# Final update matmul for node block 5 moved ahead of the misfit check, with filler matmuls added to the TensorE tail

A Trainium2 kernel in raw Bass, reviewed for correctness before it was run.

## The reference

~~~python
import numpy as np
import jax
import jax.numpy as jnp
def _softmax(x, axis=-1):
    return jax.nn.softmax(x, axis=axis)
def _gelu(x):
    return jax.nn.gelu(x, approximate=True)
def _silu(x):
    return jax.nn.silu(x)
def _sigmoid(x):
    return jax.nn.sigmoid(x)
def _layernorm(x, axis=-1, eps=1e-05):
    m = jnp.mean(x, axis=axis, keepdims=True)
    v = jnp.var(x, axis=axis, keepdims=True)
    return (x - m) / jnp.sqrt(v + eps)
def _scatter_add(tgt, idx, src, axis=0):
    return tgt.at[idx].add(src)
def _segment_sum(src, seg, n):
    return jax.ops.segment_sum(src, seg, n)
kernel_name = 'mk_gnn_preln_d1_gnn_r8_afa90a'
def setup_inputs(seed: int=0):
    np.random.seed(seed)
    _w = jnp.asarray
    def _rec_inputs():
        import jax
        import jax.numpy as jnp
        _gk = jax.random.key(seed)
        x = -0.0005121 + 1.001 * jax.random.normal(jax.random.fold_in(_gk, 1), (6250, 64), jnp.float32)
        _s = jax.random.randint(jax.random.fold_in(_gk, 2), (100000,), 0, 6250, jnp.int32)
        _d = jax.random.randint(jax.random.fold_in(_gk, 3), (100000,), 0, 6250, jnp.int32)
        _loop = jnp.arange(6250, dtype=jnp.int32)
        src = jnp.concatenate([_s, _d, _loop])
        dst = jnp.concatenate([_d, _s, _loop])
        _o = jnp.argsort(dst, stable=True)
        src = src[_o]
        dst = dst[_o]
        edge_attr_32 = -9.77346e-05 + 0.999888 * jax.random.normal(jax.random.fold_in(_gk, 12), (206250, 32), jnp.float32)
        return (x, src, dst, edge_attr_32)
    x, src, dst, edge_attr_32 = _rec_inputs()
    def _L0_gnn_setup():
        import jax, jax.numpy as jnp
        import numpy as np
        N_NODES = 6250
        N_EDGES = 200000
        NODE_DIM = 64
        EDGE_DIM = 32
        UNITS = 64
        def _glorot(key, shape):
            fan_in, fan_out = (shape[0], shape[1])
            lim = jnp.sqrt(6.0 / (fan_in + fan_out))
            return jax.random.uniform(key, shape, jnp.float32, -lim, lim)
        key = jax.random.key(seed)
        ks = jax.random.split(key, 16)
        msg_in = 2 * NODE_DIM + EDGE_DIM
        upd_in = NODE_DIM + UNITS
        return {'node_features': jax.random.normal(ks[0], (N_NODES, NODE_DIM), jnp.float32), 'edge_features': jax.random.normal(ks[1], (N_EDGES, EDGE_DIM), jnp.float32), 'senders': jax.random.randint(ks[2], (N_EDGES,), 0, N_NODES, jnp.int32), 'receivers': jnp.sort(jax.random.randint(ks[3], (N_EDGES,), 0, N_NODES, jnp.int32)), 'W1': _glorot(ks[4], (msg_in, UNITS)), 'b1': jnp.zeros((UNITS,), jnp.float32), 'W2': _glorot(ks[5], (UNITS, UNITS)), 'b2': jnp.zeros((UNITS,), jnp.float32), 'Wa1': _glorot(ks[6], (msg_in, UNITS)), 'ba1': jnp.zeros((UNITS,), jnp.float32), 'Wa2': _glorot(ks[7], (UNITS, 1)), 'ba2': jnp.zeros((1,), jnp.float32), 'Wu1': _glorot(ks[8], (upd_in, UNITS)), 'bu1': jnp.zeros((UNITS,), jnp.float32), 'Wu2': _glorot(ks[9], (UNITS, UNITS)), 'bu2': jnp.zeros((UNITS,), jnp.float32)}
    _L0_gnn_all = _L0_gnn_setup()
    _L0_gnn_in = {k: v for k, v in _L0_gnn_all.items() if k in ('W1', 'b1', 'W2', 'b2', 'Wa1', 'ba1', 'Wa2', 'ba2', 'Wu1', 'bu1', 'Wu2', 'bu2')}
    del _L0_gnn_all
    return {'x': x, 'src': src, 'dst': dst, 'edge_attr_32': edge_attr_32, 'L0_gnn_W1': _L0_gnn_in['W1'], 'L0_gnn_b1': _L0_gnn_in['b1'], 'L0_gnn_W2': _L0_gnn_in['W2'], 'L0_gnn_b2': _L0_gnn_in['b2'], 'L0_gnn_Wa1': _L0_gnn_in['Wa1'], 'L0_gnn_ba1': _L0_gnn_in['ba1'], 'L0_gnn_Wa2': _L0_gnn_in['Wa2'], 'L0_gnn_ba2': _L0_gnn_in['ba2'], 'L0_gnn_Wu1': _L0_gnn_in['Wu1'], 'L0_gnn_bu1': _L0_gnn_in['bu1'], 'L0_gnn_Wu2': _L0_gnn_in['Wu2'], 'L0_gnn_bu2': _L0_gnn_in['bu2']}
def reference(x, src, dst, edge_attr_32, L0_gnn_W1, L0_gnn_b1, L0_gnn_W2, L0_gnn_b2, L0_gnn_Wa1, L0_gnn_ba1, L0_gnn_Wa2, L0_gnn_ba2, L0_gnn_Wu1, L0_gnn_bu1, L0_gnn_Wu2, L0_gnn_bu2):
    import jax
    import jax.numpy as jnp
    def _L0_gnn_ref(node_features, edge_features, senders, receivers, W1, b1, W2, b2, Wa1, ba1, Wa2, ba2, Wu1, bu1, Wu2, bu2):
        import jax, jax.numpy as jnp
        import numpy as np
        N_NODES = 6250
        N_EDGES = 200000
        NODE_DIM = 64
        EDGE_DIM = 32
        UNITS = 64
        def _glorot(key, shape):
            fan_in, fan_out = (shape[0], shape[1])
            lim = jnp.sqrt(6.0 / (fan_in + fan_out))
            return jax.random.uniform(key, shape, jnp.float32, -lim, lim)
        act = jax.nn.swish
        msg_in = jnp.concatenate([node_features[senders], node_features[receivers], edge_features], axis=-1)
        messages = act(msg_in @ W1 + b1) @ W2 + b2
        att_logits = act(msg_in @ Wa1 + ba1) @ Wa2 + ba2
        att = jax.nn.softmax(att_logits, axis=0)
        messages = messages * att
        aggregated = jax.ops.segment_sum(messages, receivers, num_segments=node_features.shape[0])
        upd_in = jnp.concatenate([node_features, aggregated], axis=-1)
        return act(upd_in @ Wu1 + bu1) @ Wu2 + bu2
    h = jnp.maximum(_layernorm(x, axis=-1), 0.0)
    x = x + _L0_gnn_ref(h, edge_attr_32, src, dst, L0_gnn_W1, L0_gnn_b1, L0_gnn_W2, L0_gnn_b2, L0_gnn_Wa1, L0_gnn_ba1, L0_gnn_Wa2, L0_gnn_ba2, L0_gnn_Wu1, L0_gnn_bu1, L0_gnn_Wu2, L0_gnn_bu2)
    return x
_drawn_inputs = setup_inputs
def setup_inputs(seed=0):
    import zlib
    import numpy as np
    out = dict(_drawn_inputs(seed))
    spreads = {'L0_gnn_b1': (0.0, 2.0),
     'L0_gnn_b2': (0.0, 2.0),
     'L0_gnn_ba1': (0.0, 0.8),
     'L0_gnn_bu1': (0.0, 0.1),
     'L0_gnn_bu2': (0.0, 0.1)}
    factors = {'edge_attr_32': 8.0,
     'L0_gnn_W1': 8.0,
     'L0_gnn_W2': 8.0,
     'L0_gnn_Wa1': 8.0,
     'L0_gnn_Wa2': 8.0}
    for name, (base, spread) in spreads.items():
        noise = np.random.default_rng([zlib.crc32(name.encode()), seed]).standard_normal(out[name].shape)
        drawn = base * np.exp(spread * noise) if base else spread * noise
        out[name] = jnp.asarray(drawn.astype(out[name].dtype))
    for name, factor in factors.items():
        out[name] = (out[name] * factor).astype(out[name].dtype)
    return out
~~~

## The kernel before

This version passed the check below.

Parts that the change does not touch are left out, as marked.

~~~python
import concourse.bass as bass
from concourse import mybir
from contextlib import ExitStack
N_EDGES = 206250
EDGE_TILES = 20
F32 = mybir.dt.float32
I32 = mybir.dt.int32
ALU = mybir.AluOpType
ACT = mybir.ActivationFunctionType
AX = mybir.AxisListType
def build(nc, x, src, dst, dst_row, efT, W1, b1, W2, b2, Wa1, ba1, Wa2, ba2, Wu1, bu1, Wu2, bu2, out):
    N, D = x.shape
    DE, C = efT.shape
    U = W2.shape[0]
    E = N_EDGES
    P = 128
    H2 = 2 * U
    U1 = U + 1
    TG = EDGE_TILES
    GE = TG * P
    NG = -(-C // GE)
    LAST = NG - 1
    TQ = 4
    NQ = TG // TQ
    TL = (C - LAST * GE) // P
    DUP = C - E
    WIN = P - DE
    NT = -(-N // P)
    NP = NT * P
    LT = N - (NT - 1) * P
    NBT = 4
    NB = NT // NBT
    NPAIR = (NT + 1) // 2
    UT = 8
    UB = NT // UT
    RING = 6
    RUNS = 2
    SEGS = 2 * RUNS
    ACT_ODD = 6
# ... lines 40 to 42 left out
    PIECES = [(0, 4 * NBT), (4 * NBT, 8 * NBT), (8 * NBT, NT)]
    EPS = 1e-5
    LOW = -3.0e38
    p_tab = nc.dram_tensor("p_tab", (N, H2), F32).ap()
    q_tab = nc.dram_tensor("q_tab", (N, H2), F32).ap()
    ctx = ExitStack()
    with ctx:
        def sb(name, shape, dt=F32):
            return ctx.enter_context(nc.sbuf_tensor(name, shape, dt))
        def sem(name):
            return ctx.enter_context(nc.semaphore(name))
# ... lines 54 to 66 left out
        w2e = sb("w2e", [U1, U])
        wu1d = sb("wu1d", [P, P])
        wu1a = sb("wu1a", [U, U])
        wu2d = sb("wu2d", [P, P])
        bu1c = sb("bu1c", [P, 1])
        bu2b = sb("bu2b", [P, D])
        x_sb = sb("x_sb", [P, NT, D])
        hP = sb("hP", [P, NPAIR * P])
        stat = sb("stat", [P, 6, NT])
        first_i = sb("first_i", [1, NG], I32)
# ... lines 77 to 129 left out
        bank = [ctx.enter_context(nc.psum_tensor(f"bank{i}", [P, 512], F32)) for i in range(8)]
        ps_z = bank[0:NQ]
        ps_small = bank[5]
        ps_part = bank[6]
        ps_w = ps_small[:, 2 * P:2 * P + TG]
        w_run = ps_small[:, 3 * P:3 * P + 2 * TG].rearrange("p (k t) -> p k t", k=2)
# ... lines 136 to 221 left out
        def load_ef(eng, g, a, s):
            T = tiles(g)
            eng.dma_start(comb[WIN:P, a, 0:T * P], efT[:, bass.ds(g * GE, T * P)]).then_inc(s, 16)
        def load_dst_b(eng, g):
            T = tiles(g)
# ... lines 227 to 231 left out
        WS = 16 * (2 * 2 + 4 + 2 + 3 + 1 + 4)
        block = ctx.enter_context(nc.Block())
        @block.sync
        def _(sp):
# ... lines 236 to 262 left out
            for j in range(2):
                half = slice(j * D, (j + 1) * D)
                sp.dma_start(wu1d[half, half], Wu1[0:D, :]).then_inc(w_ld2, 16)
                sp.dma_start(wu2d[half, half], Wu2).then_inc(w_ld2, 16)
            def store_rows(tab, tab_t, b, i):
# ... lines 268 to 305 left out
        def _(pool):
# ... lines 307 to 311 left out
            nc.gpsimd.memset(xc[:, NT, :], 0.0).then_inc(blank, 1)
            nc.gpsimd.memset(wu1d[:], 0.0).then_inc(blank, 1)
            nc.gpsimd.memset(wu2d[:], 0.0).then_inc(blank, 1)
            nc.gpsimd.iota(iota[:], [[1, P]], base=0, channel_multiplier=0, allow_small_or_imprecise_dtypes=True).then_inc(const_ok, 1)
            nc.gpsimd.iota(row_no[:], [[0, 1]], base=0, channel_multiplier=-1, allow_small_or_imprecise_dtypes=True).then_inc(const_ok, 1)
            pool.wait_ge(zeroed, 3)
            nc.gpsimd.affine_select(out=ident[:], in_=ident[:], compare_op=ALU.not_equal, fill=1.0,
# ... lines 319 to 339 left out
            with pool.If(misfit == 1):
                nc.gpsimd.iota(tile0[:], [[P, NT]], base=0, channel_multiplier=0,
                               allow_small_or_imprecise_dtypes=True).then_inc(g_step, 1)
                def gather_all(g):
                    pool.wait_ge(g_start, g + 1)
# ... lines 345 to 359 left out
        def _(act):
# ... lines 361 to 377 left out
            def node_rows(b):
                act.wait_ge(hT_done, b + 1)
                n = (tiles_of(b) + 1) // 2 * P
                nc.scalar.activation(hP[:, 2 * b * P:2 * b * P + n], ps_hT[b % 2][:, 0:n], ACT.Relu).then_inc(h_ok, 1)
            def take_p(b):
                act.wait_ge(p_done, b + 1)
                wait(act, row_st[b % RING], written_before(b))
                for j in range(min(2 if b < ACT_ODD else 1, tiles_of(b))):
                    n = (tiles_of(b) + 1) // 2
                    nc.scalar.activation(rows[:, b % RING, j:tiles_of(b):2, :], ps_p[b % 2][j][:, 0:n * H2].rearrange("p (k u) -> p k u", u=H2),
                                         ACT.Copy).then_inc(p_act, 1)
            square(0)
            square(1)
            root(2, 0, PIECES[1][1])
            node_rows(0)
            for b in range(NB + 1):
                if b < NB:
                    node_rows(b + 1)
                take_p(b)
                if b == 1:
                    square(2)
                if b == 3:
                    root(3, *PIECES[2])
            HALF = [(0, 2 * TQ * P), (2 * TQ * P, TG * P)]
            def one_hot_abs(g, a, k):
                c0, c1 = HALF[k][0], min(HALF[k][1], tiles(g) * P)
                if k == 0:
                    act.wait_ge(dst_b_ld, 16 * (g + 1))
                    wait(act, z_done, (g - 1) * NQ)
                nc.scalar.activation(comb[0:WIN, a, c0:c1], dst_b[:, c0:c1], ACT.Abs, bias=row_of[0:WIN, bass.ds(g, 1)]).then_inc(abs_ok, 1)
            def one_hot_relu(g, a, k):
                c0, c1 = HALF[k][0], min(HALF[k][1], tiles(g) * P)
                act.wait_ge(abs_ok, 2 * g + k + 1)
                nc.scalar.activation(comb[0:WIN, a, c0:c1], comb[0:WIN, a, c0:c1], ACT.Relu, scale=-1.0, bias=ones[0:WIN, 0:1]).then_inc(comb_ok, 1)
            act.wait_ge(row_ok, 1)
            for g in range(2):
                for k in range(2):
                    one_hot_abs(g, g, k)
                    one_hot_relu(g, g, k)
            nc.scalar.activation(ref[:], ones[0:U1, 0:1].broadcast_to([U1, NP]), ACT.Copy, scale=LOW).then_inc(low_ok, 1)
            def weights(g, a):
                act.wait_ge(negm_ok, 4 * (g + 1))
                nm = neg_max[:, bass.ds(g, 1)]
                act.sem_inc(turn, 1)
                nc.scalar.activation(ps_w[:, 0:tiles(g)], lgb[:, 0:tiles(g)], ACT.Exp, bias=nm).then_inc(w_ok, 1)
                if not (isinstance(g, int) and g == 0):
                    nc.scalar.activation(fade[:, a:a + 1], neg_max[:, bass.ds(g - 1, 1)], ACT.Exp, scale=-1.0, bias=nm).then_inc(w_ok, 1)
                else:
                    nc.scalar.activation(fade[:, a:a + 1], row_no[:], ACT.Exp).then_inc(w_ok, 1)
            def group(g, a):
                nxt2 = following(g)[1]
                if is_last(g):
                    weights(g - 1, 1 - a)
                for q in range(tiles(g) // TQ):
                    act.wait_ge(z_ok, g * NQ + q + 1)
                    nc.scalar.activation(silu_rows(a, q), halves(ps_z[q][:]), ACT.Silu).then_inc(silu_ok, 1)
                    if q == 2:
                        if g > 0 and not is_last(g):
                            weights(g - 1, 1 - a)
                        if nxt2 is not None:
                            one_hot_abs(nxt2, a, 0)
                    if q == 3 and nxt2 is not None:
                        one_hot_relu(nxt2, a, 0)
                    if q == 4 and nxt2 is not None:
                        one_hot_abs(nxt2, a, 1)
                        one_hot_relu(nxt2, a, 1)
            groups(act, group)
            nc.scalar.activation(rz[:], ones[:, 0:1], ACT.Exp)
            weights(LAST, 0)
            act.wait_ge(ref_ok, 2 * LAST + 1)
            act.wait_ge(low_ok, 3)
            for b in range(UB + 1):
                c = slice(b * UT * P, (b * UT + units(b)) * P)
                nc.scalar.activation(ref[:, c], ref[:, c], ACT.Exp, bias=last_neg[0:U1, :]).then_inc(refx_ok, 1)
            act.wait_ge(flag_ok, 1)
            misfit = act.value_load(flag[0:1, 0:1], min_val=0, max_val=1)
            with act.If(misfit == 1):
                def group_any(g):
                    for q in range(tiles(g) // TQ):
                        act.wait_ge(g_zok, g * NQ + q + 1)
                        nc.scalar.activation(silu_rows(0, q), halves(ps_z[q % 2][:]), ACT.Silu).then_inc(g_th, 1)
                    act.wait_ge(g_negm, g + 1)
                    nc.scalar.activation(ps_w[:, 0:tiles(g)], lgb[:, 0:tiles(g)], ACT.Exp, bias=neg_max[:, 1:2]).then_inc(g_w, 1)
                    nc.scalar.activation(fade[:, 0:1], neg_max[:, 0:1], ACT.Exp, scale=-1.0, bias=neg_max[:, 1:2]).then_inc(g_w, 1)
                group_any(0)
                with act.Fori(1, LAST) as g:
                    group_any(g)
                group_any(LAST)
            for b in range(UB + 1):
                n = (units(b) + 1) // 2 * P
                act.wait_ge(u_done, b + 1)
                wait(act, y_done, b - 1)
                nc.scalar.activation(su[0:rows_of(b), b % 2, 0:n], ps_u[b][0:rows_of(b), 0:n], ACT.Silu, bias=bu1c[0:rows_of(b), :]).then_inc(su_ok, 1)
        @block.tensor
        def _(pe):
            pe.wait_ge(ident_ok, 1)
            pe.wait_ge(w_ld, 128)
            def transpose_rows(b):
                pe.wait_ge(hn_ok, min(b // NBT, 2) + 1)
                wait(pe, h_ok, b - 1)
                for k in range((tiles_of(b) + 1) // 2):
                    pair = xc[:, 4 * b + 2 * k:4 * b + 2 * k + 2, :].rearrange("p t d -> p (t d)")
                    last = nc.tensor.transpose(ps_hT[b % 2][:, k * P:(k + 1) * P], pair, ident[:])
                last.then_inc(hT_done, 1)
            def table_rows(b, w, done):
                for t in range(tiles_of(b)):
                    k, half = t // 2, slice(t % 2 * D, (t % 2 + 1) * D)
                    last = nc.tensor.matmul(ps_p[b % 2][t % 2][:, k * H2:(k + 1) * H2], hP[half, (2 * b + k) * P:(2 * b + k + 1) * P], w[half, :],
                                            start=True, stop=True)
                last.then_inc(done, 1)
            transpose_rows(0)
            for b in range(NB + 1):
                if b < NB:
                    transpose_rows(b + 1)
                pe.wait_ge(h_ok, b + 1)
                wait(pe, p_act, by_act(b - 2))
                wait(pe, p_dve, by_dve(b - 2))
                table_rows(b, w_p, p_done)
                if b == 9:
                    pe.wait_ge(base_ok, 1)
                    nc.tensor.matmul(ps_small[:, 0:NG], ones[0:1, :], base_f[:], start=True, stop=True).then_inc(baseB_done, 1)
            for b in range(NB + 1):
                if b == 0:
                    pe.wait_ge(p_act, by_act(NB))
                    pe.wait_ge(p_dve, by_dve(NB))
                wait(pe, q_ok, b - 1)
                table_rows(b, w_q, q_done)
            pe.wait_ge(w_ld2, WS)
            pe.wait_ge(baseB_ok, 1)
            nc.tensor.transpose(ps_ww[0:U, 0:U1], w2e[:], ident[0:U1, 0:U1]).then_inc(ww_done, 1)
            pe.wait_ge(ww_ok, 1)
            nc.tensor.matmul(ps_ww[0:U1, 0:U], w2T[:], wu1a[:], start=True, stop=True).then_inc(ww_done, 1)
            pe.wait_ge(ww_ok, 2)
            pe.wait_ge(q_ok, NB + 1)
            def zmm(g, a, q):
                if q == 0:
                    pe.wait_ge(ef_ld[a], per(a, g, 16))
                    pe.wait_ge(win_ld[a], per(a, g, 16))
                wait(pe, silu_ok, (g - 1) * NQ + q + 1)
                if q in (0, 2):
                    pe.wait_ge(comb_ok, 2 * g + 1 + q // 2)
                for t in range(q * TQ, (q + 1) * TQ):
                    last = nc.tensor.matmul(ps_z[q][:, (t % TQ) * H2:(t % TQ + 1) * H2], comb[:, a, t * P:(t + 1) * P], q_win[:, a, :],
                                            start=True, stop=True)
                last.then_inc(z_done, 1)
            def sums(g):
                pe.wait_ge(hot_ok, hots_ready(g))
                wait(pe, acc_ok, g)
                if by_tile(g):
                    pe.wait_ge(v_ok, LAST + g)
                else:
                    pe.wait_ge(run_ok, 2 * g + 2)
                if g == 1:
                    pe.wait_ge(bad_ok, 1)
                    nc.tensor.transpose(ps_part[0:1, P:2 * P], bad[:, 2:3], ident[:])
                n = products(g)
                for i in range(n):
                    what = v[:, i, :] if by_tile(g) else run_sum[:, i, :]
                    last = nc.tensor.matmul(ps_part[0:U1, 0:WIN], what, hot[:, i * WIN:(i + 1) * WIN], start=(i == 0), stop=(i == n - 1))
                last.then_inc(part_done, 1)
            def group(g, a):
                nxt = following(g)[0]
                late = not (isinstance(g, int) and g == 0)
                quarters = range(tiles(nxt) // TQ) if nxt is not None else []
                for q in [q for q in (0,) if q in quarters]:
                    zmm(nxt, 1 - a, q)
                for q in [q for q in (1, 2) if q in quarters]:
                    zmm(nxt, 1 - a, q)
                if late:
                    sums(g - 1)
                for q in [q for q in (3, 4) if q in quarters]:
                    zmm(nxt, 1 - a, q)
            def own_part(b):
                n = (units(b) + 1) // 2 * P
                wait(pe, su_ok, b - 5)
                nc.tensor.matmul(ps_u[b][0:rows_of(b), 0:n], wu1d[:, 0:rows_of(b)], hP[:, b * UT // 2 * P:b * UT // 2 * P + n], start=True, stop=False)
            for q in range(NQ):
                zmm(0, 0, q)
            groups(pe, group)
            pe.wait_ge(silu_ok, (LAST - 1) * NQ + 5)
            own_part(0)
            own_part(1)
            pe.wait_ge(silu_ok, LAST * NQ + TL // TQ)
            for b in range(2, 5):
                own_part(b)
            pe.wait_ge(acc_ok, LAST)
            pe.wait_ge(v_ok, 2 * LAST)
            for t in range(TL):
                if t in (0, TL // 2):
                    pe.wait_ge(hot_ok, hots_ready(LAST) - 1 + 2 * t // TL)
                if t == TL // 2 + 2:
                    pe.wait_ge(zp_ok, 1)
                    nc.tensor.matmul(ps_zall, ones[:], zp[:], start=True, stop=True).then_inc(zall_done, 1)
                last = nc.tensor.matmul(ps_part[0:U1, 0:WIN], v[:, t, :], hot[:, t * WIN:(t + 1) * WIN], start=(t == 0), stop=(t == TL - 1))
            last.then_inc(part_done, 1)
            pe.wait_ge(flag_ok, 1)
            misfit = pe.value_load(flag[0:1, 0:1], min_val=0, max_val=1)
            with pe.If(misfit == 1):
                def group_any(g):
                    pe.wait_ge(g_ld, (g + 1) * 48)
                    T = tiles(g)
                    for q in range(T // TQ):
                        wait(pe, g_th, g * NQ + q - 1)
                        pe.sem_inc(turn, 1)
                        for t in range(q * TQ, (q + 1) * TQ):
                            last = nc.tensor.matmul(ps_z[q % 2][:, (t % TQ) * H2:(t % TQ + 1) * H2], comb[WIN:P, 0, t * P:(t + 1) * P], q_win[WIN:P, 0, :],
                                                    start=True, stop=True)
                        last.then_inc(g_z, 1)
                    pe.wait_ge(g_pmax, g + 1)
                    nc.tensor.transpose(ps_small[0:1, 0:P], pmax[:], ident[:]).then_inc(g_maxT, 1)
                    pe.wait_ge(g_gmax, g + 1)
                    nc.tensor.matmul(ps_small[:, 0:1], ones[0:1, :], gmax[:], start=True, stop=True).then_inc(g_maxB, 1)
                    pe.wait_ge(g_v, g + 1)
                    def tile_sums(i):
                        pe.wait_ge(g_hot, i + 1)
                        for t in range(T):
                            last = nc.tensor.matmul(ps_part[0:U1, 0:P], v[:, t, :], hot_g[:, t, :], start=(t == 0), stop=(t == T - 1))
                        last.then_inc(g_part, 1)
                    pe.sem_inc(turn, 1)
                    with pe.Fori(0, NT) as i:
                        tile_sums(g * NT + i)
                group_any(0)
                with pe.Fori(1, LAST) as g:
                    group_any(g)
                group_any(LAST)
                pe.wait_ge(g_zp, 1)
                nc.tensor.matmul(ps_zall, ones[:], zp[:], start=True, stop=True).then_inc(g_zall, 1)
                own_part(2)
                own_part(3)
                pe.wait_ge(g_scale, 1)
            pe.wait_ge(scale_ok, 1)
            def aggregate(b):
                n = (units(b) + 1) // 2
                pe.wait_ge(scaled_ok, b + 1)
                for j in range(min(2, units(b))):
                    cols = acc[:, b * UT * P:(b * UT + units(b)) * P].rearrange("p (t n) -> p t n", n=P)[:, j::2, :]
                    last = nc.tensor.matmul(ps_u[b][j * U:(j + 1) * U, 0:n * P].rearrange("p (t n) -> p t n", n=P), wws[:], cols,
                                            start=False, stop=True)
                last.then_inc(u_done, 1)
            def new_rows(b):
                pe.wait_ge(su_ok, b + 1)
                wait(pe, y_ok, b - 1)
                for k in range((units(b) + 1) // 2):
                    n = D * min(2, units(b) - 2 * k)
                    last = nc.tensor.matmul(ps_y[b % 2][:, k * P:k * P + n], su[0:n, b % 2, k * P:(k + 1) * P], wu2d[0:n, 0:n], start=True, stop=True)
                last.then_inc(y_done, 1)
            own_part(5)
            for b in range(UB + 1):
                aggregate(b)
                if b == 1:
                    own_part(6)
                if b > 0:
                    new_rows(b - 1)
            new_rows(UB)
        @block.vector
        def _(dve):
            steps = [0]
            def chain(ins):
                steps[0] += 1
                ins.then_inc(dve_step, 1)
                dve.wait_ge(dve_step, steps[0])
            var, std, inv, t1, t2, scale = (stat[:, i, :] for i in (0, 3, 4, 1, 2, 5))
            def centre(h):
                ts, big = slice(*PIECES[h]), [P, PIECES[h][1] - PIECES[h][0], D]
                dve.wait_ge(x_ld[h], 32 if h == 2 else 16)
                chain(nc.vector.tensor_reduce(stat[:, 0, ts], x_sb[:, ts, :], AX.X, ALU.add))
                chain(nc.vector.tensor_scalar(stat[:, 1, ts], stat[:, 0, ts], 1.0 / D, None, ALU.mult))
                nc.vector.tensor_tensor(xc[:, ts, :], x_sb[:, ts, :], stat[:, 1, ts].unsqueeze(2).broadcast_to(big), ALU.subtract).then_inc(xc_ok, 1)
            def variance(h):
                ts = slice(*PIECES[h])
                dve.wait_ge(sq_ok, h + 1)
                chain(nc.vector.tensor_reduce(stat[:, 2, ts], sq[:, ts, :], AX.X, ALU.add))
                nc.vector.tensor_scalar(var[:, ts], stat[:, 2, ts], 1.0 / D, EPS, ALU.mult, ALU.add).then_inc(var_ok, 1)
            def inverse_root(count, a, b):
                ts = slice(a, b)
                dve.wait_ge(std_ok, count)
                chain(nc.vector.reciprocal(inv[:, ts], std[:, ts]))
                chain(nc.vector.tensor_tensor(t1[:, ts], var[:, ts], inv[:, ts], ALU.mult))
                chain(nc.vector.tensor_tensor(t2[:, ts], t1[:, ts], inv[:, ts], ALU.mult))
                chain(nc.vector.tensor_scalar(t1[:, ts], t2[:, ts], -0.5, 1.5, ALU.mult, ALU.add))
                chain(nc.vector.tensor_tensor(scale[:, ts], inv[:, ts], t1[:, ts], ALU.mult))
            def normalise(h):
                ts, big = slice(*PIECES[h]), [P, PIECES[h][1] - PIECES[h][0], D]
                nc.vector.tensor_tensor(xc[:, ts, :], xc[:, ts, :], scale[:, ts].unsqueeze(2).broadcast_to(big), ALU.mult).then_inc(hn_ok, 1)
            def take_p(b):
                dve.wait_ge(p_done, b + 1)
                wait(dve, row_st[b % RING], written_before(b))
                nc.vector.tensor_copy(rows[:, b % RING, 1::2, :], ps_p[b % 2][1][:, 0:2 * H2].rearrange("p (k u) -> p k u", u=H2)).then_inc(p_dve, 1)
            def take_q(b):
                i = NB + 1 + b
                dve.wait_ge(q_done, b + 1)
                wait(dve, row_st[i % RING], written_before(i))
                for j in range(min(2, tiles_of(b))):
                    n = (tiles_of(b) + 1) // 2
                    last = nc.vector.tensor_tensor(rows[:, i % RING, j:tiles_of(b):2, :], ps_p[b % 2][j][:, 0:n * H2].rearrange("p (k u) -> p k u", u=H2),
                                                   b_q[:].unsqueeze(1).broadcast_to([P, n, H2]), ALU.add)
                last.then_inc(q_ok, 1)
            centre(0)
            centre(1)
            variance(0)
            variance(1)
            inverse_root(1, 0, PIECES[1][1])
            normalise(0)
            centre(2)
            normalise(1)
            variance(2)
            inverse_root(2, *PIECES[2])
            normalise(2)
            dve.wait_ge(first_ld, 32)
            chain(nc.vector.tensor_copy(first_f[:], first_i[:]))
            chain(nc.vector.tensor_scalar(base_f[:], first_f[:], float(N - WIN), None, ALU.min))
            nc.vector.tensor_copy(base_i[:], base_f[:]).then_inc(base_ok, 1)
            for b in range(ACT_ODD, NB):
                take_p(b)
            dve.wait_ge(baseB_done, 1)
            dve.wait_ge(const_ok, 4)
            nc.vector.tensor_scalar(row_of[:], ps_small[:, 0:NG], -1.0, row_no[:], ALU.mult, ALU.add).then_inc(row_ok, 1)
            nc.vector.tensor_copy(base[:], ps_small[:, 0:NG]).then_inc(baseB_ok, 1)
            dve.wait_ge(w_ld2, WS)
            for b in range(NB + 1):
                take_q(b)
            dve.wait_ge(dst_ld, 16)
            dve.wait_ge(baseB_ok, 1)
            CG = LAST * TG
            nc.vector.tensor_tensor(rel[:, 0:CG].rearrange("p (g t) -> p g t", t=TG), dst_i[:, 0:CG].rearrange("p (g t) -> p g t", t=TG),
                                    base[:, 0:LAST].unsqueeze(2).broadcast_to([P, LAST, TG]), ALU.subtract).then_inc(rel_ok, 1)
            nc.vector.tensor_scalar(rel[:, CG:CG + TL], dst_i[:, CG:CG + TL], base[:, LAST:NG], None, ALU.subtract).then_inc(rel_ok, 1)
            dve.wait_ge(ww_done, 1)
            nc.vector.tensor_copy(w2T[:], ps_ww[0:U, 0:U1]).then_inc(ww_ok, 1)
            chain(nc.vector.tensor_copy(wa2c, wa2[:]))
            chain(nc.vector.tensor_copy(bu2c, bu2b[:]))
            chain(nc.vector.tensor_copy(iota_c, iota[:]))
            dve.wait_ge(ww_done, 2)
            nc.vector.tensor_copy(ww[:], ps_ww[0:U1, 0:U]).then_inc(ww_ok, 1)
            nc.vector.memset(zp[:], 0.0)
            rows_stored(dve, 2 * (NB + 1))
            chain(nc.vector.memset(s2[:, :, :, U:U1], 1.0))
            def worst_fit():
                dve.wait_ge(rel_ok, 2)
                chain(nc.vector.tensor_tensor(back[:, 0:LAST], base_f[:, 0:LAST], base_f[:, 1:NG], ALU.subtract))
                chain(nc.vector.tensor_reduce(bad1[:, 0:1], back[:, 0:LAST], AX.X, ALU.max))
                chain(nc.vector.tensor_reduce(bad[:, 0:1], rel[:], AX.X, ALU.max))
                chain(nc.vector.tensor_reduce(bad[:, 1:2], rel[:], AX.X, ALU.min))
                chain(nc.vector.tensor_scalar(bad[:, 0:1], bad[:, 0:1], float(1 - WIN), None, ALU.add))
                chain(nc.vector.scalar_tensor_tensor(bad[:, 2:3], bad[:, 1:2], -1.0, bad[:, 0:1], ALU.mult, ALU.max))
                for lo, hi, n in ((0, LAST * TG, TG // RUNS), (LAST * TG, C // P, TL // RUNS)):
                    of_run = rel[:, lo:hi].rearrange("p (r t) -> p r t", t=n)
                    for keep, end in ((first_run, 0), (fits, n - 1)):
                        nc.vector.tensor_tensor(keep[:, lo:hi].rearrange("p (r t) -> p r t", t=n), of_run,
                                                of_run[:, :, end:end + 1].broadcast_to([P, (hi - lo) // n, n]), ALU.is_equal).then_inc(run_fit, 1)
                dve.wait_ge(run_fit, 4)
                chain(nc.vector.tensor_tensor(fits[:], fits[:], first_run[:], ALU.max))
                chain(nc.vector.tensor_reduce(bad[:, 0:1], fits[:], AX.X, ALU.min))
                chain(nc.vector.tensor_scalar(bad[:, 0:1], bad[:, 0:1], -1.0, 1.0, ALU.mult, ALU.add))
                nc.vector.tensor_tensor(bad[:, 2:3], bad[:, 2:3], bad[:, 0:1], ALU.max).then_inc(bad_ok, 1)
            def set_flag():
                dve.wait_ge(misfit_ok, 1)
                chain(nc.vector.tensor_tensor(bad1[:, 2:3], bad1[:, 1:2], bad1[:, 0:1], ALU.max))
                nc.vector.tensor_scalar(flag[:], bad1[:, 2:3], 0.0, None, ALU.is_gt).then_inc(flag_ok, 1)
            def tile_hots(g, k):
                T = tiles(g)
                t0, n = k * (T // 2), T // 2
                nc.vector.tensor_tensor(hot[:, t0 * WIN:(t0 + n) * WIN].rearrange("p (t n) -> p t n", t=n),
                                        iota_c[:, 0:WIN].unsqueeze(1).broadcast_to([P, n, WIN]),
                                        rel[:, g * TG + t0:g * TG + t0 + n].unsqueeze(2).broadcast_to([P, n, WIN]), ALU.is_equal).then_inc(hot_ok, 1)
            def run_hots(g):
                n = tiles(g) // RUNS
                nc.vector.tensor_tensor(hot[:, 0:SEGS * WIN].rearrange("p (r k n) -> p r k n", r=RUNS, k=2),
                                        iota_c[:, 0:WIN].unsqueeze(1).unsqueeze(1).broadcast_to([P, RUNS, 2, WIN]),
                                        runs(rel, g)[:, :, 0::n - 1].unsqueeze(3).broadcast_to([P, RUNS, 2, WIN]), ALU.is_equal).then_inc(hot_ok, 1)
            def set_ref(g, node):
                nc.vector.tensor_scalar(ref[:, bass.ds(node, WIN)], ones[0:U1, 0:WIN], neg_max[0:U1, bass.ds(g, 1)], -1.0, ALU.mult, ALU.mult).then_inc(ref_ok, 1)
            def base_node(g):
                return dve.value_load(base_i[0:1, bass.ds(g, 1)], min_val=0, max_val=N - WIN)
            def add_part(g, a, node=None):
                node = base_node(g) if node is None else node
                dve.wait_ge(part_done, g + 1)
                if g == 1:
                    nc.vector.tensor_reduce(bad1[:, 1:2], ps_part[0:1, P:2 * P], AX.X, ALU.max).then_inc(misfit_ok, 1)
                    set_flag()
                win = acc[:, bass.ds(node, WIN)]
                nc.vector.scalar_tensor_tensor(win, win, fade[0:U1, a:a + 1], ps_part[0:U1, 0:WIN], ALU.mult, ALU.add).then_inc(acc_ok, 1)
                set_ref(g, node)
                nc.vector.scalar_tensor_tensor(zp[:], zp[:], fade[:, a:a + 1], wsum[:, a:a + 1], ALU.mult, ALU.add).then_inc(ref_ok, 1)
            def logits(a, q0, q1, silu_sem, silu_count, s_sem, base_count):
                t0, t1 = q0 * TQ, q1 * TQ
                att = s2[:, a, t0:t1, U1:U1 + U]
                dve.wait_ge(silu_sem, silu_count)
                wait(dve, s_sem, base_count)
                nc.vector.tensor_tensor(prod[:, 0:t1 - t0], att, wa2c.unsqueeze(1).broadcast_to([P, t1 - t0, U]), ALU.mult).then_inc(s_sem, 1)
                dve.wait_ge(s_sem, base_count + 1)
                nc.vector.tensor_reduce(lg[:, t0:t1], prod[:, 0:t1 - t0], AX.X, ALU.add).then_inc(s_sem, 1)
            def weigh(T, a, ab):
                nc.vector.tensor_reduce(wsum[:, a:a + 1], ps_w[:, 0:T], AX.X, ALU.add)
                return nc.vector.tensor_tensor(v[:, 0:T, :], s2[:, ab, 0:T, 0:U1], ps_w[:, 0:T].unsqueeze(2).broadcast_to([P, T, U1]), ALU.mult)
            def segment_sums(g, a):
                T = tiles(g)
                n = T // RUNS
                here = slice(g * TG, g * TG + T)
                weighed = [vs[:, k, 0:T * U1].rearrange("p (r u t) -> p r u t", r=RUNS, u=U1) for k in range(2)]
                nc.vector.tensor_tensor(w_run[:, 0, 0:T], ps_w[:, 0:T], first_run[:, here], ALU.mult).then_inc(w_run_ok, 1)
                nc.vector.scalar_tensor_tensor(w_run[:, 1, 0:T], first_run[:, here], 0.5, ps_w[:, 0:T], ALU.is_lt, ALU.mult).then_inc(w_run_ok, 1)
                for k in range(2):
                    dve.wait_ge(w_run_ok, 2 * g + 1 + k)
                    nc.vector.tensor_tensor(weighed[k].rearrange("p r u t -> p r t u"), s2[:, a, 0:T, 0:U1].rearrange("p (r t) u -> p r t u", r=RUNS),
                                            w_run[:, k, 0:T].rearrange("p (r t) -> p r t", r=RUNS).unsqueeze(3).broadcast_to([P, RUNS, n, U1]), ALU.mult).then_inc(v_ok, 1)
                for k in range(2):
                    dve.wait_ge(v_ok, 2 * g + 1 + k)
                    nc.vector.tensor_reduce(run_sum[:, k::2, :], weighed[k], AX.X, ALU.add).then_inc(run_ok, 1)
            def add_rows(g, a, q):
                dve.wait_ge(z_done, g * NQ + q + 1)
                dve.wait_ge(gath[a][q], per(a, g, 16 * TQ))
                n = 0
                if q == 3:
                    n = H2
                    nc.vector.tensor_tensor(ps_z[q][:, 0:n], ps_z[q][:, 0:n], p_rows[:, a, q * 512:q * 512 + n], ALU.add).then_inc(tile_ok, 1)
                nc.vector.tensor_tensor(ps_z[q][:, n:], ps_z[q][:, n:], p_rows[:, a, q * 512 + n:(q + 1) * 512], ALU.add).then_inc(z_ok, 1)
            def biased(g):
                T = tiles(g)
# ... lines 797 to 801 left out
            def lane_max(g):
                T = tiles(g)
# ... lines 804 to 819 left out
            def weighted(g, a):
                T = tiles(g)
# ... lines 822 to 852 left out
            def last_group(g, a):
                Q = TL // TQ
# ... lines 855 to 904 left out
            with dve.If(misfit == 1):
# ... lines 906 to 910 left out
                def group_any(g):
# ... lines 912 to 914 left out
                    T = tiles(g)
# ... lines 916 to 944 left out
                    def tile_sums(i, count):
# ... lines 946 to 950 left out
                        cols = acc[:, bass.ds(i * P, P)]
                        nc.vector.tensor_tensor(cols, cols, ps_part[0:U1, 0:P], ALU.add).then_inc(g_acc, 1)
                        dve.wait_ge(g_acc, count + 1)
                    dve.sem_inc(turn, 1)
# ... lines 955 to 964 left out
                nc.vector.memset(fade[:, 0:1], 1.0).then_inc(g_acc0, 1)
                nc.vector.memset(ps_part[0:U1, 0:WIN], 0.0).then_inc(g_acc0, 1)
                dve.wait_ge(g_acc0, 6)
            dve.wait_ge(part_done, NG)
            win = acc[:, bass.ds(node, WIN)]
            nc.vector.scalar_tensor_tensor(win, win, fade[0:U1, 0:1], ps_part[0:U1, 0:WIN], ALU.mult, ALU.add).then_inc(acc_ok, 1)
            dve.wait_ge(acc_ok, NG)
            def rescale(b):
# ... lines 973 to 988 left out
_INS = ["x"] + ["L0_gnn_" + n for n in ("W1", "b1", "W2", "b2", "Wa1", "ba1", "Wa2", "ba2", "Wu1", "bu1", "Wu2", "bu2")]
def kernel(**inputs):
# ... lines 991 to 993 left out
    P = 128
    GE = EDGE_TILES * P
# ... lines 996 to 1010 left out
    for name in ["x", "src", "dst", "dst_row", "efT"] + _INS[1:]:
        a = np.ascontiguousarray(laid[name])
        arrays[name] = a
        args.append(nc.dram_tensor(name, a.shape, mybir.dt.from_np(a.dtype), kind="ExternalInput").ap())
    args.append(nc.dram_tensor("out", inputs["x"].shape, F32, kind="ExternalOutput").ap())
# ... lines 1016 to 1019 left out
~~~

## The change

The change fills TensorE's idle time between the last edge group's segment sum and the first aggregate matmul. The block-5 half of the update product, `own_part(5)`, is issued right after the last `part_done` and reissued inside the misfit branch, which reuses the PSUM banks. Four filler matmuls from `keep_busy(4)` then write columns of the `ps_part` bank that nothing reads. They keep the TensorE clock up while VectorE folds in the last window and rescales.

~~~diff
--- before.py
+++ after.py
@@ -550,8 +550,11 @@
             def own_part(b):
                 n = (units(b) + 1) // 2 * P
                 wait(pe, su_ok, b - 5)
                 nc.tensor.matmul(ps_u[b][0:rows_of(b), 0:n], wu1d[:, 0:rows_of(b)], hP[:, b * UT // 2 * P:b * UT // 2 * P + n], start=True, stop=False)
+            def keep_busy(n):
+                for i in range(n):
+                    nc.tensor.matmul(ps_part[:, 2 * P:4 * P], wu1d[:], hP[:, 0:2 * P], start=True, stop=True)
             for q in range(NQ):
                 zmm(0, 0, q)
             groups(pe, group)
             pe.wait_ge(silu_ok, (LAST - 1) * NQ + 5)
@@ -569,8 +572,10 @@
                     pe.wait_ge(zp_ok, 1)
                     nc.tensor.matmul(ps_zall, ones[:], zp[:], start=True, stop=True).then_inc(zall_done, 1)
                 last = nc.tensor.matmul(ps_part[0:U1, 0:WIN], v[:, t, :], hot[:, t * WIN:(t + 1) * WIN], start=(t == 0), stop=(t == TL - 1))
             last.then_inc(part_done, 1)
+            own_part(5)
+            keep_busy(4)
             pe.wait_ge(flag_ok, 1)
             misfit = pe.value_load(flag[0:1, 0:1], min_val=0, max_val=1)
             with pe.If(misfit == 1):
                 def group_any(g):
@@ -603,8 +608,9 @@
                 pe.wait_ge(g_zp, 1)
                 nc.tensor.matmul(ps_zall, ones[:], zp[:], start=True, stop=True).then_inc(g_zall, 1)
                 own_part(2)
                 own_part(3)
+                own_part(5)
                 pe.wait_ge(g_scale, 1)
             pe.wait_ge(scale_ok, 1)
             def aggregate(b):
                 n = (units(b) + 1) // 2
@@ -620,9 +626,8 @@
                 for k in range((units(b) + 1) // 2):
                     n = D * min(2, units(b) - 2 * k)
                     last = nc.tensor.matmul(ps_y[b % 2][:, k * P:k * P + n], su[0:n, b % 2, k * P:(k + 1) * P], wu2d[0:n, 0:n], start=True, stop=True)
                 last.then_inc(y_done, 1)
-            own_part(5)
             for b in range(UB + 1):
                 aggregate(b)
                 if b == 1:
                     own_part(6)
~~~

## The check

The check is the build for the chip, then a run in the instruction-level simulator with its race detector on. The run must end, and the outputs must be finite and agree with the reference within bounds. The ways it can end:

A. it passes
B. a data race: two accesses to the same memory (SBUF, PSUM or DRAM) that nothing orders, a PSUM bank conflict among them
C. a semaphore race: a wait that different increments can meet, or an increment or clear that is not ordered with a wait and can change what the wait sees
D. deadlock or hang: instructions wait on each other for ever, whether the build finds the cycle, the simulator stops, or the run times out
E. NaN or inf turns up in an output or on the way
F. wrong values: finite, but they differ from the reference by more than the check allows
G. a read of memory that was never written or still holds another tile's data, or an access out of bounds
H. the build refuses the kernel: no space, an operand or instruction that the hardware rules do not allow, or a check of the builder such as low-precision accumulation
I. the chip stops the program with an error

## The review, before the run

**New PSUM writes.** `keep_busy` issues `nc.tensor.matmul(ps_part[:, 2 * P:4 * P], wu1d[:], hP[:, 0:2 * P], start=True, stop=True)` four times. `ps_part` is `bank[6]`, so each one writes columns 256-511 of bank 6 on all 128 partitions.

**Who else touches bank 6 then.** The last sum ends with `last.then_inc(part_done, 1)`. VectorE does `dve.wait_ge(part_done, NG)` and then reads `ps_part[0:U1, 0:WIN]` in the final `scalar_tensor_tensor`. That is columns 0-95 on partitions 0-64, the same bank and quadrants 0-2.

**What orders the two.** After `part_done`, TensorE runs `own_part(5)` and `keep_busy(4)` with no wait on `acc_ok`. The next wait is `flag_ok`, which was raised around group 1 and comes after the fillers anyway. The read's completion is `acc_ok` = `NG`, and TensorE never waits for that value. The first later link is `scaled_ok`, in `aggregate`, after the fillers. The fillers and the VectorE read are therefore unordered.

**Disjoint columns do not help.** The Trainium skill's page "PSUM — Partial Sum Buffer" says two engines on one bank and 32-partition quadrant collide even at different columns, and that guarding must be by bank. The earlier code kept to this:
- `sums` does `wait(pe, acc_ok, g)` before any write to bank 6.
- The `bad` transpose into `ps_part[0:1, P:2 * P]` sits behind that same wait.
- TensorE waits for `baseB_ok` before it writes `ps_ww`.

**Likely overlap in time.** VectorE still has the `zall_done` work, the flag load and the `If` before its read. TensorE has `own_part(5)` at 512 fp32 columns, then four 256-column fillers. The fillers are meant to run while VectorE works, so the read can easily fall inside them.

**own_part(5).** It fills a whole bank: `units(5)` = 8, n = 512, 128 rows. It formerly followed `scale_ok`; now it follows only `part_done`. The line that defines `ps_u` is not shown.
- If `ps_u[5]` is bank 5, `ps_w` is drained: TensorE has waited for `v_ok` = 2·LAST, and `zp_ok` covers the `wsum` read.
- If it shares a bank with `ps_zall`, it overwrites the total before `scale_ok`, which is a second race.
- If it were bank 6, it would overwrite the window being read.

The copy reissued in the misfit branch also comes before `pe.wait_ge(g_scale, 1)`, so the author seems to place `ps_zall` in another bank.

**Checked and found safe.**
- Written bits: the fillers' `start=True` clears bits in bank 6, but that accumulation group is already complete. The next visible writers there use `start=True`. Values in columns 0-95 are untouched.
- Block 5 accumulation: `own_part(5)` starts the group and `aggregate(5)` adds with `start=False`. The fillers are in bank 6 and do not disturb it if `ps_u[5]` is elsewhere.
- Operands: `wu1d` is covered by `pe.wait_ge(w_ld2, WS)`. `hP` was complete before the `q_tab` rows and is only read. No unwritten bytes are read.
- Semaphores: the new matmuls carry no increments, so no count moves. In `own_part(5)`, `wait(pe, su_ok, 0)` asks for nothing.
- Deadlock: no new wait was added, and `part_done` is still raised before the new work.
- Shapes: K = 128, M = 128, N = 256 fits one bank.
- Misfit branch: blocks 2, 3 and 5 are redone after their banks are reused. These inputs are expected to skip it.

**Least trusted place:** `keep_busy(4)` directly after `part_done`, in the bank VectorE is about to read. The repair is to target a bank no other engine uses then, or, on the path that skips the misfit branch, to wait for `acc_ok` ≥ `NG` first.

Chances: A 15%, B 77%, C 1%, D 1%, E 1%, F 3%, G 1%, H 1%, I 0%.

Forecast: B

## The result

The version failed with a data race.

~~~text
PsumBankConflict: PSUM bank conflict (core 0): DVE READ(bank6) and the earlier PE WRITE(bank6) both use PSUM bank 6, partitions 0-31, and nothing orders them: the earlier instruction is PE instruction #2098 and engine DVE is only synchronized with PE instructions through #2093. Two engines may not access one 2048-byte PSUM bank within the same 32-partition quadrant at the same time, reads included and whether or not their bytes overlap (here partitions 0-127 on PE and 0-64 on DVE): the bank is one single-ported RAM per partition and the hardware does not arbitrate. On trn2 the NEFF runs to completion and NRT reports TRAINIUM_NC_ERROR_TYPE_PSUM_COLLISION (NRT_EXEC_COMPLETED_WITH_ERR, code 1004), a colliding read can return corrupted data and a colliding Activation or DVE write is mostly dropped; measured for every pairing of a PE write, an Activation read or write and a DVE read or write in one block, clean across quadrants and across banks. Order the two with a semaphore wait, or put them on different banks. (neuron-cc's scheduler fences such pairs, in a pass concourse does not run; Tile serializes the accesses to each PSUM bank.)
Prior Instruction I-12422 :  PE Matmult out=[dt.float32@bank6_set+256:[[512, 128], [1, 256]]] in=[dt.float32@hP_set:[[3200, 128], [1, 256]], dt.float32@wu1d_set:[[128, 128], [1, 128]]] start_tensor_calc=True stop_tensor_calc=True tile_size=(128, 128) tile_position=(0, 0) 
Current Instruction I-19336 : DVE TensorScalarPtr out=[dt.float32@acc_set:R[DVE_tmp_19334][[6272, 65], [1, 96]]] in=[dt.float32@acc_set:R[DVE_tmp_19334][[6272, 65], [1, 96]], dt.float32@fade_set:[[2, 65], [1, 1]], dt.float32@bank6_set:[[512, 65], [1, 96]]] op0=AluOpType.mult reverse0=False op1=AluOpType.add reverse1=False apply_transpose=False is_tensor_scalar_addr=False is_scalar_tensor_tensor=True is_tensor_tensor_scan=False negate_second_output=False  update:S[acc_ok]++1
~~~

## The repair

A later version passed the same check. Against the failing version:

~~~diff
--- before.py
+++ after.py
@@ -545,21 +545,21 @@
                     zmm(nxt, 1 - a, q)
                 if late:
                     sums(g - 1)
                 for q in [q for q in (3, 4) if q in quarters]:
                     zmm(nxt, 1 - a, q)
             def own_part(b):
                 n = (units(b) + 1) // 2 * P
                 wait(pe, su_ok, b - 5)
                 nc.tensor.matmul(ps_u[b][0:rows_of(b), 0:n], wu1d[:, 0:rows_of(b)], hP[:, b * UT // 2 * P:b * UT // 2 * P + n], start=True, stop=False)
-            def keep_busy(n):
+            def keep_busy(out, n):
                 for i in range(n):
-                    nc.tensor.matmul(ps_part[:, 2 * P:4 * P], wu1d[:], hP[:, 0:2 * P], start=True, stop=True)
+                    nc.tensor.matmul(out, wu1d[:], hP[:, 0:4 * P], start=True, stop=True)
             for q in range(NQ):
                 zmm(0, 0, q)
             groups(pe, group)
             pe.wait_ge(silu_ok, (LAST - 1) * NQ + 5)
             own_part(0)
             own_part(1)
             pe.wait_ge(silu_ok, LAST * NQ + TL // TQ)
             for b in range(2, 5):
                 own_part(b)
@@ -567,20 +567,20 @@
             pe.wait_ge(v_ok, 2 * LAST)
             for t in range(TL):
                 if t in (0, TL // 2):
                     pe.wait_ge(hot_ok, hots_ready(LAST) - 1 + 2 * t // TL)
                 if t == TL // 2 + 2:
                     pe.wait_ge(zp_ok, 1)
                     nc.tensor.matmul(ps_zall, ones[:], zp[:], start=True, stop=True).then_inc(zall_done, 1)
                 last = nc.tensor.matmul(ps_part[0:U1, 0:WIN], v[:, t, :], hot[:, t * WIN:(t + 1) * WIN], start=(t == 0), stop=(t == TL - 1))
             last.then_inc(part_done, 1)
+            keep_busy(ps_u[5][:], 2)
             own_part(5)
-            keep_busy(4)
             pe.wait_ge(flag_ok, 1)
             misfit = pe.value_load(flag[0:1, 0:1], min_val=0, max_val=1)
             with pe.If(misfit == 1):
                 def group_any(g):
                     pe.wait_ge(g_ld, (g + 1) * 48)
                     T = tiles(g)
                     for q in range(T // TQ):
                         wait(pe, g_th, g * NQ + q - 1)
                         pe.sem_inc(turn, 1)
~~~

## Why

The fault is the target of the fillers. `keep_busy(4)` issues `nc.tensor.matmul(ps_part[:, 2 * P:4 * P], wu1d[:], hP[:, 0:2 * P], start=True, stop=True)` four times. `ps_part` is `bank[6]`, so each filler writes columns 256-511 of bank 6 on partitions 0-127. The message shows this as `dt.float32@bank6_set+256:[[512, 128], [1, 256]]`.

At that point VectorE still has to read bank 6. Its final fold waits with `dve.wait_ge(part_done, NG)`, then reads `ps_part[0:U1, 0:WIN]`. U1 is 65 and WIN is 128 - 32 = 96, which matches `dt.float32@bank6_set:[[512, 65], [1, 96]]` and the `S[acc_ok]++1` in the message.

`add_part` has an instruction of the same form. Its earlier reads are ruled out, because TensorE passes `pe.wait_ge(acc_ok, LAST)` before the last group's sums. Outside the misfit branch, of the bank 6 reads printed, that leaves the final fold to meet the fillers, and it is the read the message names.

`part_done` orders that read after the last sum, and nothing orders it against the fillers behind that sum. TensorE never waits for `acc_ok` to reach NG. Its next waits, `flag_ok` and `scale_ok`, stand after the fillers.

The numbers in the message fit. If the matmul carrying the last `part_done` is #2093, then `own_part(5)` is #2094 and the fillers are #2095 to #2098. VectorE "is only synchronized with PE instructions through #2093", and the conflict names #2098. The tool does not print this numbering, so the mapping is a count from the code. By the same count the other three fillers are equally unordered.

Different columns are no defence, since the rule is per bank and 32-partition quadrant. Partitions 0-64 share quadrants 0 to 2 with the fillers.

The repair makes the output an argument and calls `keep_busy(ps_u[5][:], 2)`. The fillers no longer write bank 6 between the last sum and the wait for `flag_ok`, so the final read no longer meets them. This is a cure: the conflicting access is gone and the checker is no less strict.

Moving the call ahead of `own_part(5)` is the second necessary half. The fillers now write the bank that holds block 5's partial product. Placed after `own_part(5)`, they would destroy that product. Placed before it, `own_part(5)` overwrites them with `start=True` over n = 512 columns, on the same engine in program order.

Widening the operand to `hP[:, 0:4 * P]` and cutting the count to 2 has nothing to do with the race. Two times 512 columns equals four times 256, so the amount of filler is unchanged.

The early `own_part(5)` and its copy in the misfit branch stay in the passing version, so neither is the cause. The line defining `ps_u` is left out. That its block 5 entry is free of unordered users at this point rests on the passing run. In the failing run VectorE reached the final fold synchronized with nothing on TensorE past the fillers, so it had not been through the misfit branch; the passing run does not say whether that branch was taken.

## On a chip

It can do harm on a chip: the Trainium skill's page "PSUM — Partial Sum Buffer" reports that a TensorE write and a VectorE read overlapping in one bank and quadrant raise PSUM_COLLISION, with the run ending in status 1004 and the read mostly returning wrong data, even at disjoint columns. A corrupted read here would go into `acc` and so into the output. Whether the two would overlap in time on a given run is shown by nothing here; the checker objects to the missing order.

## The review in hindsight

The forecast and the cause were right. The deciding step was to list the waits after `part_done` and find that "TensorE never waits for that value", meaning `acc_ok` at NG, and then to compare banks and quadrants instead of columns.

One support for it is weak. `ps_ww` and `baseB_ok` are offered as an example of guarding by bank. The read that `baseB_ok` reports is of `ps_small`, which is bank 5, but the line that places `ps_ww` is left out, so the printed code does not show that the two share a bank. The waits on `acc_ok` carried the point alone.

The second suspicion, that an early `own_part(5)` might overwrite `ps_zall` or the window, was rightly left conditional on the missing `ps_u` line. The later version keeps that early call and passes, which closes it for the path that was run. The first repair the review proposed, another bank that no other engine uses then, is the one made.

## What to carry to other kernels

When matmuls are added only to keep TensorE busy, treat their output as a real PSUM write: name its bank, list every engine that may still read or write that bank, and find the wait that orders each one. Unused columns of a bank in use are not free space, because the conflict is by bank and 32-partition quadrant. A semaphore raised by the producer orders the consumer after it, but does not hold back the producer's next write; that needs a wait that the consumer can satisfy only after its read is complete. If a filler shares a bank with the same engine's later product, check that it is issued first, that the product starts its group by overwriting, that the bank holds nothing still needed, and that no other engine can still be using it.
